# A change to a kernel

A Trainium2 kernel in raw Bass. Each change is traced through the code before it is run; then its result is given, and at the end why.

## The inputs

The reference program's inputs, by name, type and shape:

~~~text
x: float32 [1, 128, 256]
ctx_768: float32 [1, 12544, 192]
L0_xattn_Wq: float32 [256, 256]
L0_xattn_bq: float32 [256]
L0_xattn_Wk: float32 [192, 256]
L0_xattn_bk: float32 [256]
L0_xattn_Wv: float32 [192, 256]
L0_xattn_bv: float32 [256]
L0_xattn_W1: float32 [256, 512]
L0_xattn_b1: float32 [512]
L0_xattn_W2: float32 [512, 256]
L0_xattn_b2: float32 [256]
L0_attn_c_attn_w: float32 [256, 768]
L0_attn_c_attn_b: float32 [768]
L0_attn_c_proj_w: float32 [256, 256]
L0_attn_c_proj_b: float32 [256]
L0_ffn_Wg: float32 [256, 8]
L0_ffn_bg: float32 [8]
L0_ffn_W1: float32 [8, 256, 1024]
L0_ffn_b1: float32 [8, 1024]
L0_ffn_W2: float32 [8, 1024, 256]
L0_ffn_b2: float32 [8, 256]
L1_xattn_Wq: float32 [256, 1024]
L1_xattn_Wk: float32 [192, 1024]
L1_xattn_Wv: float32 [192, 1024]
L1_xattn_Wo: float32 [1024, 256]
L1_xattn_bo: float32 [256]
L1_attn_W: float32 [256, 256]
L1_ffn_router_kernel_DE: float32 [256, 8]
L1_ffn_kernel_gating_EDF: float32 [8, 256, 512]
L1_ffn_kernel_up_EDF: float32 [8, 256, 512]
L1_ffn_kernel_down_EFD: float32 [8, 512, 256]
~~~

## The kernel

This version passes the check below. Parts that the changes do not touch are left out, as marked.

~~~python
from contextlib import ExitStack
import concourse.bass as bass
from concourse import mybir
F32 = mybir.dt.float32
F16 = mybir.dt.float16
ALU = mybir.AluOpType
ACT = mybir.ActivationFunctionType
AX = mybir.AxisListType
P = 128
EPS = 1e-5
EXP_SHIFT = 8 * 0.6931471805599453
class Queue:
    def __init__(self, sem):
        self.sem, self.count, self.steps, self.known = sem, 0, [], {}
    def do(self, build):
        self.steps.append([build, None])
        return self
    def mark(self):
        assert self.steps[-1][1] is None
        self.count += 1
        self.steps[-1][1] = self.sem
        return (self.sem, self.count)
    def wait(self, *tokens):
        for sem, value in tokens:
            if self.known.get(sem.name, 0) < value:
                self.known[sem.name] = value
                self.steps.append([lambda e, s=sem, v=value: e.wait_ge(s, v), "wait"])
        return self
    def settle(self):
        token = self.mark()
        self.wait(token)
        return token
    def run(self, engine):
        for build, sem in self.steps:
            ins = build(engine)
            if sem is not None and sem != "wait":
                ins.then_inc(sem, 1)
class Landing:
    def __init__(self, sem):
        self.sem, self.total = sem, 0
    def load(self, queue, out, in_):
        self.total += 16
        queue.steps.append([lambda e, o=out, i=in_, s=self.sem: e.dma_start(o, i).then_inc(s, 16), "wait"])
        return (self.sem, self.total)
def perceiver_kernel(nc, d, out):
    _, N_TOK, D = d["x"].shape
    _, M, C = d["ctx_768"].shape
    H = 16
    NE = d["L0_ffn_Wg"].shape[1]
# ... lines 50 to 52 left out
    NT = M // P
    CH = 7
    NCH = NT // CH
    assert NT % CH == 0
    CW = CH * C
    VS = 32.0
    MAXC = 448
    MAXB = 2
    NMAX = M // (MAXC * MAXB)
    assert NMAX * MAXC * MAXB == M
    DIRECT = (2, 5, 8, 11)
    CB_ROW = C - P
    R_ROW, C_ROW, K_C = 64, 66, 68
    ctx = ExitStack()
    with ctx:
        def sb(name, shape, dt):
            return ctx.enter_context(nc.sbuf_tensor(name, shape, dt))
        def sem(name):
            return ctx.enter_context(nc.semaphore(name))
# ... lines 72 to 74 left out
        ctxT_c = sb("ctxT_c", [P, M], F16)
        q_all = sb("q_all", [P, 5, H * P], F16)
        q_a_hi, q_a_lo, q_b, q_c, q_m = (q_all[:, n, :] for n in range(5))
        scratch = q_all[:, :, :].rearrange("p a b -> p (a b)").bitcast(F32)
        p16 = sb("p16", [P, 4, 8 * P], F16)
        stage = sb("stage", [P, 2 * CW + 2 * CW], F32)
        ctx32 = stage[:, 0:2 * CW].rearrange("p (s n) -> p s n", s=2)
        ctx16 = stage[:, 2 * CW:4 * CW].bitcast(F16).rearrange("p (s t c) -> p s t c", s=2, t=CH)
        tail = stage[:, 4096:4 * CW]
        bias2 = tail[0:8, 0:D]
        wg = tail[:, 256:272].rearrange("p (a n) -> p a n", a=2)
        bias_rows = tail[0:8, 784:784 + D]
        wv16 = sb("wv16", [P, 4, 1024], F16)
        v16 = sb("v16", [P, 2, 8 * 130], F16)
        W = sb("W", [P, 9744], F32)
        x = sb("x_tok", [P, D], F32)
        xn = sb("xn", [P, D], F32)
        xnT = sb("xnT", [P, 2, P], F32)
        att = sb("att", [P, 1024], F32)
        ident = sb("ident", [P, P], F32)
        ident16 = sb("ident16", [P, P], F16)
# ... lines 96 to 102 left out
        ps = ctx.enter_context(nc.psum_tensor("ps", [P, 8, 512], F32))
        def row_select(n):
            return ident[0:8, n:n + 1].to_broadcast([8, P])
        pe, act, dve, pool, sp = (Queue(sem(f"{n}_done")) for n in ("pe", "act", "dve", "pool", "sp"))
        ld_x = Landing(sem("ld_x"))
        ld_bias = Landing(sem("ld_bias"))
        ld_w = Landing(sem("ld_w"))
        ld_w2 = Landing(sem("ld_w2"))
        ld_exp = [Landing(sem(f"ld_exp{n}")) for n in range(3)]
        ld_ctx = [Landing(sem(f"ld_ctx{n}")) for n in range(2)]
        ld_rows = Landing(sem("ld_rows"))
        st_out = Landing(sem("st_out"))
        def mm(out, lhsT, rhs, start, stop, **kw):
            pe.do(lambda e: e.matmul(out, lhsT, rhs, start=start, stop=stop, **kw))
        def tp(out, in_, idt):
            pe.do(lambda e: e.transpose(out, in_, idt))
        def copy(q, out, in_):
            if q is act:
                q.do(lambda e: e.copy(out, in_))
            else:
                q.do(lambda e: e.tensor_copy(out, in_))
        def tt(q, out, a, b, op):
            q.do(lambda e: e.tensor_tensor(out, a, b, op))
        def ts(q, out, a, s1, s2, op0, op1=None):
            if op1 is None:
                q.do(lambda e: e.tensor_scalar(out, a, s1, None, op0))
            else:
                q.do(lambda e: e.tensor_scalar(out, a, s1, s2, op0, op1))
        def reduce(out, in_, axis, op):
            return dve.do(lambda e: e.tensor_reduce(out, in_, axis, op))
        def reciprocal(out, in_):
            return dve.do(lambda e: e.reciprocal(out, in_))
        def exp(out, in_, scale=1.0):
            act.do(lambda e: e.activation(out, in_, ACT.Exp, scale=scale))
        def scaled(out, in_):
            act.do(lambda e: e.mul(out, in_, VS))
        def clear(out, value):
            dve.do(lambda e: e.memset(out, value))
        def gelu(out, in_, bias):
            act.do(lambda e: e.activation(out, in_, ACT.Gelu_apprx_tanh, bias=bias))
        def weigh(y, w):
            dve.do(lambda e: e.scalar_tensor_tensor(out=x[:, :], in0=y, scalar=w, in1=x[:, :],
                                                    op0=ALU.mult, op1=ALU.add))
        def bc(ap, axis, shape):
            return ap.unsqueeze(axis).to_broadcast(shape)
        def layernorm(ready, bank=0):
            stats, mv, rstd = small[:, 0:6], small[:, 6:8], small[:, 8:9]
            dve.wait(*ready)
            dve.do(lambda e: e.bn_stats(stats, x[:, :])).settle()
            dve.do(lambda e: e.bn_aggr(mv, stats)).settle()
            ts(dve, rstd, mv[:, 1:2], EPS, None, ALU.add)
            var_ready = dve.mark()
            pool.wait(var_ready)
            tt(pool, rstd, rstd, minus_half[:, :], ALU.pow)
            rstd_ready = pool.mark()
            dve.wait(rstd_ready)
            ts(dve, xn[:, :], x[:, :], mv[:, 0:1], rstd, ALU.subtract, ALU.mult)
            normed = dve.mark()
            pe.wait(normed)
            for i in range(2):
                tp(ps[:, bank, i * P:(i + 1) * P], xn[:, i * P:(i + 1) * P], ident[:, :])
            turned = pe.mark()
            act.wait(turned)
            copy(act, xnT[:, :, :], ps[:, bank, 0:2 * P].rearrange("p (a b) -> p a b", a=2))
            return act.mark()
        def residual(y, ready):
            dve.wait(ready)
            tt(dve, x[:, :], y, x[:, :], ALU.add)
            return dve.settle()
        def transpose_act(src, n, dst, ready, bank, idt=None):
            pe.wait(*ready)
            for i in range(n):
                tp(ps[:, bank + i // 4, (i % 4) * P:(i % 4 + 1) * P], src[:, i * P:(i + 1) * P], ident[:, :])
            turned = pe.mark()
            act.wait(turned)
            nb = -(-n // 4)
            w = min(n, 4) * P
            copy(act, dst.rearrange("p (b i) q -> p b (i q)", b=nb), ps[:, bank:bank + nb, 0:w])
            return act.mark()
# ... lines 182 to 196 left out
        for t, n, w in ((head16, 8, 16), (head64, 2, 64)):
            pool.do(lambda e, t=t, n=n, w=w: e.affine_select(
                out=t[:, :], in_=t[:, :], compare_op=ALU.is_ge, fill=0.0, base=w - 1,
                pattern=[[w, n]], channel_multiplier=-1))
        pool.do(lambda e: e.affine_select(out=lower[:, :, :], in_=lower[:, :, :], compare_op=ALU.is_ge,
                                          fill=0.0, base=-1, pattern=[[1, NE], [-1, NE]],
                                          channel_multiplier=0))
        constants = pool.mark()
        dve.do(lambda e: e.memset(ctxT_c[CB_ROW:P, :], 1.0))
        dve.do(lambda e: e.memset(q_c[CB_ROW:P, :], 0.0))
        dve.do(lambda e: e.memset(q_m[CB_ROW:P, :], 0.0))
        col_in = att[:, 0:P]
        dve.do(lambda e: e.memset(col_in, 0.0))
        blank = dve.mark()
        dve.wait(constants)
        copy(dve, ident16[:, :], ident[:, :])
        ident16_ready = dve.mark()
        x_in = ld_x.load(sp, x[:, :], d["x"][0])
        sp.wait(blank)
        CL, row = {}, 0
        for name, n in (("L0_xattn_bq", 2), ("L0_xattn_bk", 2), ("L0_xattn_bv", 2), ("L0_xattn_b1", 4),
                        ("L0_attn_c_attn_b", 4)):
            CL[name] = row
# ... lines 220 to 226 left out
        def col(name, i):
            return cols[:, CL[name] + i:CL[name] + i + 1]
        pe.wait(constants, biases_in)
        tp(ps[:, 7, 0:P], col_in, ident[:, :])
        turned = pe.mark()
        act.wait(turned)
        copy(act, cols[:, :], ps[:, 7, 0:P])
        cols_ready = act.mark()
        pe.wait(cols_ready)
        dve.wait(cols_ready)
        def wview(off, a, b):
            return W[:, off:off + a * b].rearrange("p (a b) -> p a b", a=a)
        def by_rows(region, a, n):
            return region[:, 0:a * n].rearrange("p (a n) -> p a n", a=a)
        def load_blocks(landing, region, src):
            a, n = src.shape[0] // P, src.shape[1]
            return landing.load(sp, by_rows(region, a, n), src.rearrange("(a p) n -> p a n", p=P))
        def load_split(landing, region, src):
            n = src.shape[1]
            landing.load(sp, region[:, 0:n], src[0:P, :])
            return landing.load(sp, region[0:CB_ROW, n:2 * n], src[P:C, :])
        class XA:
            pass
        L0 = XA()
        L0.dh, L0.hp, L0.mask, L0.scale = 16, 8, head16, 0.25
        L0.wq, L0.wk, L0.wkT = W[:, 0:512], W[:, 512:1024], W[:, 1024:1536]
        L0.wv = W[:, 1536:2048]
        L0.inner = H * L0.dh
        L0.rows = W[0:1, 0:1024]
        L1 = XA()
        L1.dh, L1.hp, L1.mask, L1.scale = 64, 2, head64, 0.125
        L1.wq, L1.wk, L1.wkT = W[:, 0:2048], W[:, 2048:4096], W[:, 4096:6144]
        L1.wv, L1.wo = stage[:, 0:2048], stage[:, 2048:4096]
        L1.inner = H * L1.dh
        L1.rows = stage[0:1, 0:1024]
        W1_OFF, W2_OFF = 2048, 3072
        CA_OFF = 4096
        cp = tail[:, 272:784].rearrange("p (a n) -> p a n", a=2)
        load_blocks(ld_w, L0.wq, d["L0_xattn_Wq"])
        l0_proj_in = load_split(ld_w, L0.wk, d["L0_xattn_Wk"])
        ctx_dram = d["ctx_768"][0].rearrange("(p t) c -> p (t c)", p=P)
        split_done = [None, None]
        read_done = [None, None]
        halves = {}
        HI_BANK, B_BANK, LO_BANK = (0, 1), (2, 3), 4
        def split_chunk(c):
            slot = c % 2
            if split_done[slot]:
                sp.wait(split_done[slot])
            landed = ld_ctx[slot].load(sp, ctx32[:, slot, :], ctx_dram[:, c * CW:(c + 1) * CW])
            whole = ctx32[:, slot, :].rearrange("p (t c) -> p t c", t=CH)
            hi, lo = ctx16[:, slot, :, 0:C], ctx16[:, slot, :, C:2 * C]
            act.wait(landed)
            if read_done[slot]:
                act.wait(read_done[slot])
            copy(act, hi, whole)
            hi_ready = act.mark()
            low = dve
            low.wait(landed, hi_ready)
            if read_done[slot]:
                low.wait(read_done[slot])
            tt(low, lo, whole, hi, ALU.subtract)
            halves[c] = split_done[slot] = low.mark()
        evac = {}
        def turn_chunk(c):
            slot = c % 2
            banks = (HI_BANK[c % 2], B_BANK[c % 2], LO_BANK)
            hi, b, lo = (ps[:, n, :].bitcast(F16) for n in banks)
            pe.wait(halves[c], ident16_ready)
            if c >= 2:
                pe.wait(*evac[c - 2][0:2])
            for t in range(CH):
                s = slice(t * P, (t + 1) * P)
                tp(hi[:, s], ctx16[:, slot, t, 0:P], ident16[:, :])
            hi_turned = pe.mark()
            for t in range(CH):
                s = slice(t * P, (t + 1) * P)
                tp(b[0:CB_ROW, s], ctx16[:, slot, t, P:C], ident16[:, :])
                tp(b[CB_ROW:P, s], ctx16[:, slot, t, C + P:2 * C], ident16[:, :])
            b_turned = pe.mark()
            if c >= 1:
                pe.wait(evac[c - 1][2])
            for t in range(CH):
                s = slice(t * P, (t + 1) * P)
                tp(lo[:, s], ctx16[:, slot, t, C:C + P], ident16[:, :])
            read_done[slot] = lo_turned = pe.mark()
            s, w = slice(c * CH * P, (c + 1) * CH * P), CH * P
            act.wait(hi_turned)
            copy(act, ctxT_a_hi[:, s], hi[:, 0:w])
            hi_out = act.mark()
            dve.wait(b_turned)
            copy(dve, ctxT_b[:, s], b[:, 0:w])
            b_out = dve.mark()
            dve.wait(lo_turned)
            copy(dve, ctxT_a_lo[:, s], lo[:, 0:w])
            lo_out = dve.mark()
            pool.wait(b_out, blank)
            copy(pool, ctxT_c[0:CB_ROW, s], ctxT_b[0:CB_ROW, s])
            evac[c] = (hi_out, b_out, lo_out, pool.mark())
        def split_wv(L, ready):
            n = L.inner
            wvA, wvB = L.wv[:, 0:n], L.wv[0:CB_ROW, n:2 * n]
            act.wait(ready)
            scaled(wvA, wvA)
            scaled(wvB, wvB)
            got = act.mark()
            dve.wait(got)
            copy(dve, wv16[:, 0, 0:n], wvA)
            copy(dve, wv16[0:CB_ROW, 2, 0:n], wvB)
            copy(dve, wv16[CB_ROW:P, 2, 0:n], wvB)
            dve.settle()
            tt(dve, wv16[:, 1, 0:n], wvA, wv16[:, 0, 0:n], ALU.subtract)
            tt(dve, wv16[0:CB_ROW, 3, 0:n], wvB, wv16[0:CB_ROW, 2, 0:n], ALU.subtract)
            for b in range(2):
                v4 = v_tile(L, b)
                clear(v4[:, :, L.dh:L.dh + 1], 1.0)
                clear(v4[:, :, L.dh + 1:L.dh + 2], 0.0)
            return dve.mark()
        def v_tile(L, b):
            w = 2 * L.dh + 2
            return v16[:, b, 0:8 * w].rearrange("p (h c) -> p h c", h=8)
        def fold_queries(L, wq_ready, bq, bk, xnT_ready, banks):
            nI = L.inner // P
            hp = L.hp
            wq, wkT = by_rows(L.wq, 2, L.inner), by_rows(L.wkT, nI, 256)
            wkA, wkB = L.wk[:, 0:L.inner], L.wk[0:CB_ROW, L.inner:2 * L.inner]
            qT = p16[:, 0, 0:2 * P].bitcast(F32)
            spread = p16[:, 1:3, :].rearrange("p a b -> p (a b)").bitcast(F32)[:, 0:hp * P].rearrange(
                "p (h q) -> p h q", h=hp)
            qbank = banks[0][2]
            pe.wait(wq_ready, constants, xnT_ready)
            wkT_out = []
            for i in range(0, nI, 2):
                bank = banks[(i // 2) % len(banks)][0]
                if i // 2 >= len(banks):
                    pe.wait(wkT_out[-len(banks)])
                for j in range(2):
                    tp(ps[:, bank, j * C:j * C + P], wkA[:, (i + j) * P:(i + j + 1) * P], ident[:, :])
                    tp(ps[:, bank, j * C + P:(j + 1) * C], wkB[:, (i + j) * P:(i + j + 1) * P],
                       ident[0:CB_ROW, 0:CB_ROW])
                turned = pe.mark()
                act.wait(turned)
                src = ps[:, bank, 0:2 * C].rearrange("p (j c) -> p j c", j=2)
                copy(act, wkT[:, i:i + 2, 0:C], src)
                copy(act, wkT[:, i:i + 2, C:256], src[:, :, P:C])
                wkT_out.append(act.mark())
                yield
            pe.wait(wkT_out[-1], xnT_ready)
            folded, q_free, spread_free, rows_in = [], None, None, None
            for i in range(nI):
                if q_free:
# ... lines 378 to 394 left out
                for j in range(0, hp, 4):
# ... lines 396 to 400 left out
                    if n >= len(banks):
                        pe.wait(folded[n - len(banks)])
                    rhs = spread[:, j:j + nh, :]
                    mm(ps[:, bank_a, 0:w], wkT[:, i, 0:P], rhs, True, True)
# ... lines 405 to 409 left out
                    s = slice((i * hp + j) * P, (i * hp + j + nh) * P)
                    act.wait(got)
                    copy(act, q_a_hi[:, s], ps[:, bank_a, 0:w])
                    copy(act, q_b[:, s], ps[:, bank_b, 0:w])
                    hi_ready = act.mark()
                    dve.wait(hi_ready)
                    tt(dve, q_a_lo[:, s], ps[:, bank_a, 0:w], q_a_hi[:, s], ALU.subtract)
                    tt(dve, q_c[0:CB_ROW, s], ps[0:CB_ROW, bank_b, 0:w], q_b[0:CB_ROW, s], ALU.subtract)
                    copy(dve, q_m[0:CB_ROW, s], q_b[0:CB_ROW, s])
                    if bk:
                        chi, clo = (att[0:1, n * 256:(n + 1) * 256].bitcast(F16) for n in range(2))
                        if rows_in:
                            dve.wait(rows_in)
                        copy(dve, chi, ps[0:1, bank_c, 0:w])
                        dve.settle()
# ... lines 425 to 427 left out
                    if bk:
                        sp.wait(done)
                        for q in (q_c, q_m):
                            for r, part in ((C_ROW, chi), (C_ROW + 1, clo)):
# ... lines 432 to 434 left out
            if rows_in:
                pe.wait(rows_in)
            L.folded = folded[-1]
        def attend(L, q_free=()):
            mpart = small[:, 64:64 + H * (len(DIRECT) + 1)].rearrange("p (h s) -> p h s", h=H)
            mx = small[:, 192:192 + H]
            BLK = MAXC * MAXB
# ... lines 442 to 445 left out
            taken = [L.folded] * 4
            total_copied = 0
            rows_in = []
            def shift_rows(g):
                m = mx[:, 8 * g:8 * g + 8]
                reduce(m, mpart[:, 8 * g:8 * g + 8, :], AX.X, ALU.max).settle()
                ts(dve, m, m, -1.0, EXP_SHIFT, ALU.mult, ALU.add)
                shift_ready = dve.mark()
                n = (8 * g + 8) * NMAX % 4
                pe.wait(shift_ready, left[n])
                for j in range(8):
                    tp(ps[0:1, 2 * n + j // 4, (j % 4) * P:(j % 4 + 1) * P], m[:, j:j + 1], ident[:, :])
                turned = pe.mark()
                hi, lo = (L.rows[:, k * 512:(k + 1) * 512].bitcast(F16) for k in range(2))
                row = ps[0:1, 2 * n:2 * n + 2, :].rearrange("p a b -> p (a b)")
                dve.wait(turned, *rows_in)
                copy(dve, hi, row)
                dve.settle()
                tt(dve, lo, row, hi, ALU.subtract)
                left[n] = dve.mark()
                sp.wait(left[n])
                for k, part in enumerate((hi, lo)):
                    landed = ld_rows.load(sp, q_c[R_ROW + k:R_ROW + k + 1, 1024 * g:1024 * (g + 1)], part)
                return landed
            for h in range(H):
                hs = slice(h * P, (h + 1) * P)
                n_copied, n_direct = 0, 0
                for s in range(NMAX):
                    half = (h * NMAX + s) % 4
                    if left[half]:
                        pe.wait(left[half])
                    for b in range(MAXB):
                        k0 = (s * MAXB + b) * MAXC
# ... lines 479 to 509 left out
                    tt(dve, running[:, 0:w], running[:, 0:w], running[:, w:2 * w], ALU.max)
                    dve.settle()
                reduce(mpart[:, h, n_direct:n_direct + 1], running[:, 0:w], AX.X, ALU.max).settle()
                if h % 8 == 7:
                    rows_in.append(shift_rows(h // 8))
            dh, vw = L.dh, 2 * L.dh + 2
            per_bank = 512 // vw if dh == 64 else 8
            V_BANK, O_BANK = 4, 5
            gw = 8 * dh
            def out_cols(h):
                o = (h % per_bank) * vw
                return ps[:, O_BANK + h // per_bank, o:o + vw]
# ... lines 522 to 524 left out
            p_free = [None, None]
            pe.wait(L.wv_ready, *left)
            act.wait(*taken)
            S_BANKS = (0, 1, 2, 3) if L is L1 else (0, 1, 2, 3, 6, 7)
            att_ready = None
            for g in range(2):
                pe.wait(rows_in[g])
                pending = None
                for t in range(NT + 1):
                    if t < NT:
                        b = t % 2
# ... lines 536 to 549 left out
                        for j in range(2):
                            bank = S_BANKS[unit % len(S_BANKS)]
                            unit += 1
                            if bank in sc_free:
                                pe.wait(sc_free[bank])
                            for n, (key, q, wv) in enumerate(terms):
                                rhs = q[0:key.shape[0], g * 1024 + j * 512:g * 1024 + (j + 1) * 512]
# ... lines 557 to 565 left out
                            if j == 0:
# ... lines 567 to 572 left out
                                v_free = dve.mark()
                            dve.wait(exped)
                            tt(dve, plo, ps[:, bank, :], phi, ALU.subtract)
                            sc_free[bank] = low = dve.mark()
                    if pending is not None:
                        pb, pready, pt = pending
                        pe.wait(*pready)
                        if pt == 0 and att_ready:
# ... lines 581 to 605 left out
                    tt(dve, a, a, bc(i, 2, [P, nh, dh]), ALU.mult)
                att_ready = dve.settle()
            return (att_ready,)
        split_chunk(0)
        xnT_ready = layernorm((x_in,), 5)
        steps = fold_queries(L0, l0_proj_in, "L0_xattn_bq", "L0_xattn_bk", xnT_ready, ((5, 6, 7),))
        for c in range(NCH):
            if c + 1 < NCH:
                split_chunk(c + 1)
            if c == 1:
                load_split(ld_w2, L0.wv, d["L0_xattn_Wv"])
                load_blocks(ld_w2, W[:, W1_OFF:], d["L0_xattn_W1"])
                load_blocks(ld_w2, W[:, W2_OFF:], d["L0_xattn_W2"])
# ... lines 619 to 621 left out
        for _ in steps:
            pass
        L0.wv_ready = split_wv(L0, l0_rest_in)
        EXPERT0 = (stage[:, 0:4096], W[:, 5632:9728], W[:, 0:4096])
        def load_expert0(e, *free):
            region = EXPERT0[e % 3]
            sp.wait(*free)
            load_blocks(ld_exp[e % 3], region[:, 0:2048], d["L0_ffn_W1"][e])
            return load_blocks(ld_exp[e % 3], region[:, 2048:4096], d["L0_ffn_W2"][e])
        chunks_read = (halves[NCH - 1], halves[NCH - 2], halves[NCH - 3], read_done[0], read_done[1])
        sp.wait(*chunks_read)
        dve.wait(*chunks_read)
        clear(bias_rows, 0.0)
        sp.wait(dve.settle())
        BR = {}
        for n, (name, lo_, w) in enumerate((("L0_xattn_b2", 0, D), ("L0_attn_c_attn_b", 2 * D, D),
# ... lines 638 to 645 left out
        loaded = [load_expert0(0), load_expert0(1)]
        pe.wait(*evac[NCH - 2], *evac[NCH - 1])
        att_ready = attend(L0)
        attT = scratch[:, 0:2 * P].rearrange("p (a q) -> p a q", a=2)
# ... lines 650 to 654 left out
        turned = pe.mark()
        dve.wait(turned)
        for i in range(2):
            ts(dve, attT[:, i, :], ps[:, 0, i * P:(i + 1) * P], col("L0_xattn_bv", i), None, ALU.add)
        ready = dve.mark()
        pe.wait(ready)
        w1, w2 = wview(W1_OFF, 2, 512), wview(W2_OFF, 4, D)
        for f in range(4):
            for a in range(2):
                mm(ps[:, 1, f * P:(f + 1) * P], w1[:, a, f * P:(f + 1) * P], attT[:, a, :], a == 0, a == 1)
        ready = pe.mark()
        dve.wait(ready)
        for f in range(4):
            ts(dve, hT[:, f, :], ps[:, 1, f * P:(f + 1) * P], col("L0_xattn_b1", f), 0.0, ALU.add, ALU.max)
        ready = dve.mark()
        pe.wait(ready)
        for f in range(4):
            mm(ps[:, 2, 0:D], hT[:, f, :], w2[:, f, :], f == 0, False)
# ... lines 673 to 675 left out
        xnT_ready = layernorm(())
# ... lines 677 to 681 left out
        prob = scratch[:, 2816:2816 + 2048].rearrange("p (h q) -> p h q", h=H)
        pe.wait(xnT_ready)
        for n in range(4):
            for a in range(2):
# ... lines 686 to 714 left out
        def by4(t):
            return t.rearrange("p (b j) -> p b j", b=4)
# ... lines 717 to 722 left out
        exped = act.mark()
        dve.wait(exped)
        reduce(tot, prob, AX.X, ALU.add).settle()
        reciprocal(tot, tot).settle()
        pe.wait(exped)
        for h in range(H):
            tp(ps[:, h // 4, (h % 4) * P:(h % 4 + 1) * P], prob[:, h, :], ident[:, :])
        turned = pe.mark()
        act.wait(turned)
        copy(act, probT[:, 0:8, :].rearrange("p (b j) q -> p b (j q)", b=2), ps[:, 0:2, :])
        t1 = act.mark()
        dve.wait(turned)
        copy(dve, probT[:, 8:16, :].rearrange("p (b j) q -> p b (j q)", b=2), ps[:, 2:4, :])
        t2 = dve.mark()
# ... lines 737 to 739 left out
        ready = pe.mark()
        dve.wait(ready)
        tt(dve, att[:, 0:D].rearrange("p (h d) -> p h d", h=H), ps[:, 4, 0:D].rearrange("p (h d) -> p h d", h=H),
           bc(tot, 2, [P, H, 16]), ALU.mult)
        ready = dve.mark()
# ... lines 745 to 749 left out
        x_ready = residual(ps[:, 6, 0:D], pe.mark())
        def gate(logits, ready, second_softmax):
            pr, w, mxe, tot = small[:, 240:248], small[:, 248:256], small[:, 256:257], small[:, 257:258]
            rank = small[:, 264:272]
            grid, eq = small[:, 272:336], small[:, 336:400]
            g3, q3 = (t.rearrange("p (e j) -> p e j", e=NE) for t in (grid, eq))
            dve.wait(ready)
            reduce(mxe, logits, AX.X, ALU.max).settle()
            ts(dve, pr, logits, mxe, None, ALU.subtract)
# ... lines 759 to 797 left out
        xnT_ready = layernorm(())
        pe.wait(xnT_ready)
        for a in range(2):
            mm(ps[:, 1, 0:NE], xnT[:, a, :], wg[:, a, :], a == 0, False)
# ... lines 802 to 814 left out
        NF = F0 // P
        hT2 = [scratch[:, 2048 * 0 + 1024 * n:1024 * (n + 1)].rearrange("p (f q) -> p f q", f=NF) for n in range(2)]
        h_free, y_free, hidden = [None, None], [None, None], [None, None]
        def hidden0(e_):
            b = e_ % 2
            w1 = by_rows(EXPERT0[e_ % 3][:, 0:2048], 2, F0)
            pe.wait(loaded[e_])
            if hidden[b]:
                pe.wait(hidden[b])
            for k in range(NF // 4):
                bank = 2 + 2 * b + k
                for j in range(4):
                    f = 4 * k + j
                    for a in range(2):
                        mm(ps[:, bank, j * P:(j + 1) * P], w1[:, a, f * P:(f + 1) * P], xnT[:, a, :], a == 0, a == 1)
                summed = pe.mark()
                act.wait(summed)
                if h_free[b]:
                    act.wait(h_free[b])
                for j in range(4):
                    gelu(hT2[b][:, 4 * k + j, :], ps[:, bank, j * P:(j + 1) * P], col("L0_ffn_b1", e_ * NF + 4 * k + j))
            hidden[b] = act.mark()
        def down0(e_):
            b = e_ % 2
            w2 = by_rows(EXPERT0[e_ % 3][:, 2048:4096], NF, D)
            pe.wait(hidden[b])
            if y_free[b]:
                pe.wait(y_free[b])
            for f in range(NF):
                mm(ps[:, 6 + b, 0:D], hT2[b][:, f, :], w2[:, f, :], f == 0, f == NF - 1)
            y = pe.mark()
            h_free[b] = y
            dve.wait(y)
            weigh(ps[:, 6 + b, 0:D], w_e[:, e_:e_ + 1])
            y_free[b] = dve.settle()
        for e_ in range(NE + 1):
            if e_ < NE:
                hidden0(e_)
            if e_:
                down0(e_ - 1)
                done = h_free[(e_ - 1) % 2]
                if e_ + 2 < NE:
                    loaded.append(load_expert0(e_ + 2, done))
                elif e_ + 2 == NE:
                    sp.wait(done)
                    load_blocks(ld_w, L1.wq, d["L1_xattn_Wq"])
                    l1_proj_in = load_split(ld_w, L1.wk, d["L1_xattn_Wk"])
                elif e_ + 1 == NE:
                    sp.wait(done)
                    load_split(ld_w2, L1.wv, d["L1_xattn_Wv"])
                    l1_wv_in = load_blocks(ld_w2, L1.wo, d["L1_xattn_Wo"])
        x_ready = y_free[(NE - 1) % 2]
        xnT_ready = layernorm(())
        dve.do(lambda e: e.memset(q_c[CB_ROW:P, :], 0.0))
        dve.do(lambda e: e.memset(q_m[CB_ROW:P, :], 0.0)).settle()
        act.wait((dve.sem, dve.count))
        for _ in fold_queries(L1, l1_proj_in, None, None, xnT_ready, ((2, 3, 4), (5, 6, 7))):
            pass
        L1.wv_ready = split_wv(L1, l1_wv_in)
        EXPERT1 = (W[:, 0:3072], W[:, 3072:6144], W[:, 6656:9728])
        wa, wr = by_rows(W[:, 6144:6656], 2, D), by_rows(W[:, 9728:], 2, NE)
        def load_expert1(e, *free):
            region = EXPERT1[e % 3]
            sp.wait(*free)
            load_blocks(ld_exp[e % 3], region[:, 0:1024], d["L1_ffn_kernel_gating_EDF"][e])
            load_blocks(ld_exp[e % 3], region[:, 1024:2048], d["L1_ffn_kernel_up_EDF"][e])
            return load_blocks(ld_exp[e % 3], region[:, 2048:3072], d["L1_ffn_kernel_down_EFD"][e])
        sp.wait(L1.folded)
        load_blocks(ld_bias, W[:, 6144:6656], d["L1_attn_W"])
        gate_in = load_blocks(ld_bias, W[:, 9728:], d["L1_ffn_router_kernel_DE"])
# ... lines 885 to 895 left out
        xnT_ready = layernorm(())
        prob, mask = scratch[:, 0:128], scratch[:, 128:256]
        mx, tot, vac, spr = small[:, 16:17], small[:, 17:18], small[:, 18:19], small[:, 19:20]
        wsum = small[:, 20:22]
        pe.wait(xnT_ready)
        for a in range(2):
            mm(ps[:, 1, 0:P], xnT[:, a, :], xnT[:, a, :], a == 0, a == 1)
# ... lines 903 to 947 left out
        xnT_ready = layernorm(())
        pe.wait(xnT_ready, gate_in)
        for a in range(2):
            mm(ps[:, 1, 0:NE], xnT[:, a, :], wr[:, a, :], a == 0, a == 1)
        w_e = gate(ps[:, 1, 0:NE], pe.mark(), True)
        fuse = [scratch[:, 1024 * n:1024 * n + NF1 * P].rearrange("p (f q) -> p f q", f=NF1) for n in range(2)]
        sig = [scratch[:, 1024 * n + 512:1024 * n + 512 + NF1 * P] for n in range(2)]
        h_free, y_free, fused = [None, None], [None, None], [None, None]
        def hidden1(e_):
# ... lines 957 to 969 left out
            act.wait(made[0])
            if fused[b]:
                act.wait(fused[b])
            exp(sig[b], gp, scale=-1.0)
            exped = act.mark()
            dve.wait(exped)
            ts(dve, sig[b], sig[b], 1.0, None, ALU.add)
            dve.settle()
            reciprocal(sig[b], sig[b]).settle()
            tt(dve, sig[b], gp, sig[b], ALU.mult)
            dve.settle()
            dve.wait(made[1])
            if h_free[b]:
                dve.wait(h_free[b])
# ... lines 984 to 998 left out
        for e_ in range(NE + 1):
            if e_ < NE:
                hidden1(e_)
            if e_:
                down1(e_ - 1)
                if e_ + 2 < NE:
                    loaded.append(load_expert1(e_ + 2, h_free[(e_ - 1) % 2]))
        sp.wait(y_free[(NE - 1) % 2])
        sp.wait(st_out.load(sp, out[0], x[:, :]))
        block = ctx.enter_context(nc.Block())
        block.tensor(pe.run)
# ... lines 1010 to 1013 left out
_OUTS = [((1, 128, 256), "float32")]
def kernel(**inputs):
# ... lines 1016 to 1021 left out
    for name in inputs:
        a = _np.ascontiguousarray(inputs[name])
        arrays[f"in_{name}_dram"] = a
        args[name] = nc.dram_tensor(f"in_{name}_dram", a.shape, _mybir.dt.from_np(a.dtype), kind="ExternalInput").ap()
    shape, dtype = _OUTS[0]
    out = nc.dram_tensor("out_0_dram", shape, _mybir.dt.from_np(_np.dtype(dtype)), kind="ExternalOutput").ap()
# ... lines 1028 to 1031 left out
~~~

## The check

Each version is built for the chip and then run in the instruction-level simulator with its race detector on. The run must end, and the outputs must be finite and agree with the reference within bounds. A version can fail by a data race, a semaphore race, a deadlock, NaN or inf, wrong values, a read of memory that it has not written, or a refusal by the build. The simulator fills memory that was never written with NaN and refuses most reads of bytes that still belong to an earlier tile.

## Change 1, to the kernel above

~~~diff
--- before.py
+++ after.py
@@ -1,4 +1,5 @@
 from contextlib import ExitStack
+import numpy as np
 import concourse.bass as bass
 from concourse import mybir
 F32 = mybir.dt.float32
@@ -9,6 +10,7 @@
 P = 128
 EPS = 1e-5
 EXP_SHIFT = 8 * 0.6931471805599453
+ONES16 = float(np.array([0x3C003C00], np.uint32).view(np.float32)[0])
 class Queue:
     def __init__(self, sem):
         self.sem, self.count, self.steps, self.known = sem, 0, [], {}
@@ -77,9 +79,9 @@
         q_a_hi, q_a_lo, q_b, q_c, q_m = (q_all[:, n, :] for n in range(5))
         scratch = q_all[:, :, :].rearrange("p a b -> p (a b)").bitcast(F32)
         p16 = sb("p16", [P, 4, 8 * P], F16)
-        stage = sb("stage", [P, 2 * CW + 2 * CW], F32)
-        ctx32 = stage[:, 0:2 * CW].rearrange("p (s n) -> p s n", s=2)
-        ctx16 = stage[:, 2 * CW:4 * CW].bitcast(F16).rearrange("p (s t c) -> p s t c", s=2, t=CH)
+        stage = sb("stage", [P, 4 * CW], F32)
+        ctx16 = [stage[:, n * CW:(n + 1) * CW].bitcast(F16).rearrange("p (t c) -> p t c", t=CH)
+                 for n in range(4)]
         tail = stage[:, 4096:4 * CW]
         bias2 = tail[0:8, 0:D]
         wg = tail[:, 256:272].rearrange("p (a n) -> p a n", a=2)
@@ -87,6 +89,7 @@
         wv16 = sb("wv16", [P, 4, 1024], F16)
         v16 = sb("v16", [P, 2, 8 * 130], F16)
         W = sb("W", [P, 9744], F32)
+        ctx32 = [W[:, 5632 + n * CW:5632 + (n + 1) * CW] for n in range(3)]
         x = sb("x_tok", [P, D], F32)
         xn = sb("xn", [P, D], F32)
         xnT = sb("xnT", [P, 2, P], F32)
@@ -109,7 +112,7 @@
         ld_w = Landing(sem("ld_w"))
         ld_w2 = Landing(sem("ld_w2"))
         ld_exp = [Landing(sem(f"ld_exp{n}")) for n in range(3)]
-        ld_ctx = [Landing(sem(f"ld_ctx{n}")) for n in range(2)]
+        ld_ctx = [Landing(sem(f"ld_ctx{n}")) for n in range(3)]
         ld_rows = Landing(sem("ld_rows"))
         st_out = Landing(sem("st_out"))
         def mm(out, lhsT, rhs, start, stop, **kw):
@@ -134,12 +137,12 @@
             return dve.do(lambda e: e.reciprocal(out, in_))
         def exp(out, in_, scale=1.0):
             act.do(lambda e: e.activation(out, in_, ACT.Exp, scale=scale))
-        def scaled(out, in_):
-            act.do(lambda e: e.mul(out, in_, VS))
-        def clear(out, value):
-            dve.do(lambda e: e.memset(out, value))
+        def clear(q, out, value):
+            q.do(lambda e: e.memset(out, value))
         def gelu(out, in_, bias):
             act.do(lambda e: e.activation(out, in_, ACT.Gelu_apprx_tanh, bias=bias))
+        def silu(out, in_):
+            act.do(lambda e: e.activation(out, in_, ACT.Silu))
         def weigh(y, w):
             dve.do(lambda e: e.scalar_tensor_tensor(out=x[:, :], in0=y, scalar=w, in1=x[:, :],
                                                     op0=ALU.mult, op1=ALU.add))
@@ -201,10 +204,11 @@
         pool.do(lambda e: e.affine_select(out=lower[:, :, :], in_=lower[:, :, :], compare_op=ALU.is_ge,
                                           fill=0.0, base=-1, pattern=[[1, NE], [-1, NE]],
                                           channel_multiplier=0))
-        constants = pool.mark()
-        dve.do(lambda e: e.memset(ctxT_c[CB_ROW:P, :], 1.0))
-        dve.do(lambda e: e.memset(q_c[CB_ROW:P, :], 0.0))
-        dve.do(lambda e: e.memset(q_m[CB_ROW:P, :], 0.0))
+        constants = pool.settle()
+        for t in (q_c, q_m):
+            pool.do(lambda e, t=t: e.memset(t[CB_ROW:P, :].bitcast(F32), 0.0))
+        pool.do(lambda e: e.memset(ctxT_c[CB_ROW:P, :].bitcast(F32), ONES16))
+        rows_blank = pool.settle()
         col_in = att[:, 0:P]
         dve.do(lambda e: e.memset(col_in, 0.0))
         blank = dve.mark()
@@ -212,7 +216,7 @@
         copy(dve, ident16[:, :], ident[:, :])
         ident16_ready = dve.mark()
         x_in = ld_x.load(sp, x[:, :], d["x"][0])
-        sp.wait(blank)
+        sp.wait(blank, rows_blank)
         CL, row = {}, 0
         for name, n in (("L0_xattn_bq", 2), ("L0_xattn_bk", 2), ("L0_xattn_bv", 2), ("L0_xattn_b1", 4),
                         ("L0_attn_c_attn_b", 4)):
@@ -265,31 +269,27 @@
         load_blocks(ld_w, L0.wq, d["L0_xattn_Wq"])
         l0_proj_in = load_split(ld_w, L0.wk, d["L0_xattn_Wk"])
         ctx_dram = d["ctx_768"][0].rearrange("(p t) c -> p (t c)", p=P)
-        split_done = [None, None]
-        read_done = [None, None]
-        halves = {}
+        landed, halves = {}, {}
+        turned = {}
         HI_BANK, B_BANK, LO_BANK = (0, 1), (2, 3), 4
+        def load_chunk(c):
+            if c >= 3:
+                sp.wait(halves[c - 3])
+            landed[c] = ld_ctx[c % 3].load(sp, ctx32[c % 3], ctx_dram[:, c * CW:(c + 1) * CW])
         def split_chunk(c):
-            slot = c % 2
-            if split_done[slot]:
-                sp.wait(split_done[slot])
-            landed = ld_ctx[slot].load(sp, ctx32[:, slot, :], ctx_dram[:, c * CW:(c + 1) * CW])
-            whole = ctx32[:, slot, :].rearrange("p (t c) -> p t c", t=CH)
-            hi, lo = ctx16[:, slot, :, 0:C], ctx16[:, slot, :, C:2 * C]
-            act.wait(landed)
-            if read_done[slot]:
-                act.wait(read_done[slot])
+            whole = ctx32[c % 3].rearrange("p (t c) -> p t c", t=CH)
+            hi, lo = ctx16[c % 4][:, :, 0:C], ctx16[c % 4][:, :, C:2 * C]
+            act.wait(landed[c])
+            if c >= 4:
+                act.wait(turned[c - 4])
             copy(act, hi, whole)
             hi_ready = act.mark()
-            low = dve
-            low.wait(landed, hi_ready)
-            if read_done[slot]:
-                low.wait(read_done[slot])
-            tt(low, lo, whole, hi, ALU.subtract)
-            halves[c] = split_done[slot] = low.mark()
+            dve.wait(landed[c], hi_ready)
+            tt(dve, lo, whole, hi, ALU.subtract)
+            halves[c] = dve.mark()
         evac = {}
         def turn_chunk(c):
-            slot = c % 2
+            c16 = ctx16[c % 4]
             banks = (HI_BANK[c % 2], B_BANK[c % 2], LO_BANK)
             hi, b, lo = (ps[:, n, :].bitcast(F16) for n in banks)
             pe.wait(halves[c], ident16_ready)
@@ -297,19 +297,19 @@
                 pe.wait(*evac[c - 2][0:2])
             for t in range(CH):
                 s = slice(t * P, (t + 1) * P)
-                tp(hi[:, s], ctx16[:, slot, t, 0:P], ident16[:, :])
+                tp(hi[:, s], c16[:, t, 0:P], ident16[:, :])
             hi_turned = pe.mark()
             for t in range(CH):
                 s = slice(t * P, (t + 1) * P)
-                tp(b[0:CB_ROW, s], ctx16[:, slot, t, P:C], ident16[:, :])
-                tp(b[CB_ROW:P, s], ctx16[:, slot, t, C + P:2 * C], ident16[:, :])
+                tp(b[0:CB_ROW, s], c16[:, t, P:C], ident16[:, :])
+                tp(b[CB_ROW:P, s], c16[:, t, C + P:2 * C], ident16[:, :])
             b_turned = pe.mark()
             if c >= 1:
                 pe.wait(evac[c - 1][2])
             for t in range(CH):
                 s = slice(t * P, (t + 1) * P)
-                tp(lo[:, s], ctx16[:, slot, t, C:C + P], ident16[:, :])
-            read_done[slot] = lo_turned = pe.mark()
+                tp(lo[:, s], c16[:, t, C:C + P], ident16[:, :])
+            turned[c] = lo_turned = pe.mark()
             s, w = slice(c * CH * P, (c + 1) * CH * P), CH * P
             act.wait(hi_turned)
             copy(act, ctxT_a_hi[:, s], hi[:, 0:w])
@@ -320,32 +320,36 @@
             dve.wait(lo_turned)
             copy(dve, ctxT_a_lo[:, s], lo[:, 0:w])
             lo_out = dve.mark()
-            pool.wait(b_out, blank)
+            pool.wait(b_out)
             copy(pool, ctxT_c[0:CB_ROW, s], ctxT_b[0:CB_ROW, s])
             evac[c] = (hi_out, b_out, lo_out, pool.mark())
         def split_wv(L, ready):
             n = L.inner
             wvA, wvB = L.wv[:, 0:n], L.wv[0:CB_ROW, n:2 * n]
-            act.wait(ready)
-            scaled(wvA, wvA)
-            scaled(wvB, wvB)
-            got = act.mark()
-            dve.wait(got)
-            copy(dve, wv16[:, 0, 0:n], wvA)
-            copy(dve, wv16[0:CB_ROW, 2, 0:n], wvB)
-            copy(dve, wv16[CB_ROW:P, 2, 0:n], wvB)
-            dve.settle()
-            tt(dve, wv16[:, 1, 0:n], wvA, wv16[:, 0, 0:n], ALU.subtract)
-            tt(dve, wv16[0:CB_ROW, 3, 0:n], wvB, wv16[0:CB_ROW, 2, 0:n], ALU.subtract)
+            pool.wait(ready)
+            ts(pool, wvA, wvA, VS, None, ALU.mult)
+            pool.settle()
+            copy(pool, wv16[:, 0, 0:n], wvA)
+            pool.settle()
+            tt(pool, wv16[:, 1, 0:n], wvA, wv16[:, 0, 0:n], ALU.subtract)
+            pool.settle()
+            ts(pool, wvB, wvB, VS, None, ALU.mult)
+            pool.settle()
+            copy(pool, wv16[0:CB_ROW, 2, 0:n], wvB)
+            pool.settle()
+            tt(pool, wv16[0:CB_ROW, 3, 0:n], wvB, wv16[0:CB_ROW, 2, 0:n], ALU.subtract)
+            pool.settle()
+            copy(pool, wv16[CB_ROW:P, 2, 0:n], wvB)
+            pool.settle()
             for b in range(2):
                 v4 = v_tile(L, b)
-                clear(v4[:, :, L.dh:L.dh + 1], 1.0)
-                clear(v4[:, :, L.dh + 1:L.dh + 2], 0.0)
-            return dve.mark()
+                clear(pool, v4[:, :, L.dh:L.dh + 1], 1.0)
+                clear(pool, v4[:, :, L.dh + 1:L.dh + 2], 0.0)
+            return pool.mark()
         def v_tile(L, b):
             w = 2 * L.dh + 2
             return v16[:, b, 0:8 * w].rearrange("p (h c) -> p h c", h=8)
-        def fold_queries(L, wq_ready, bq, bk, xnT_ready, banks):
+        def fold_queries(L, wq_ready, bq, bk, get_xnT, banks, wk_banks):
             nI = L.inner // P
             hp = L.hp
             wq, wkT = by_rows(L.wq, 2, L.inner), by_rows(L.wkT, nI, 256)
@@ -354,12 +358,14 @@
             spread = p16[:, 1:3, :].rearrange("p a b -> p (a b)").bitcast(F32)[:, 0:hp * P].rearrange(
                 "p (h q) -> p h q", h=hp)
             qbank = banks[0][2]
-            pe.wait(wq_ready, constants, xnT_ready)
+            pe.wait(wq_ready, constants)
+            if L is L0:
+                pe.wait(get_xnT())
             wkT_out = []
             for i in range(0, nI, 2):
-                bank = banks[(i // 2) % len(banks)][0]
-                if i // 2 >= len(banks):
-                    pe.wait(wkT_out[-len(banks)])
+                bank = wk_banks[(i // 2) % len(wk_banks)]
+                if i // 2 >= len(wk_banks):
+                    pe.wait(wkT_out[-len(wk_banks)])
                 for j in range(2):
                     tp(ps[:, bank, j * C:j * C + P], wkA[:, (i + j) * P:(i + j + 1) * P], ident[:, :])
                     tp(ps[:, bank, j * C + P:(j + 1) * C], wkB[:, (i + j) * P:(i + j + 1) * P],
@@ -371,7 +377,7 @@
                 copy(act, wkT[:, i:i + 2, C:256], src[:, :, P:C])
                 wkT_out.append(act.mark())
                 yield
-            pe.wait(wkT_out[-1], xnT_ready)
+            pe.wait(wkT_out[-1], get_xnT())
             folded, q_free, spread_free, rows_in = [], None, None, None
             for i in range(nI):
                 if q_free:
@@ -446,27 +452,29 @@
             taken = [L.folded] * 4
             total_copied = 0
             rows_in = []
-            def shift_rows(g):
+            def shift_rows(g, banks, *free):
                 m = mx[:, 8 * g:8 * g + 8]
                 reduce(m, mpart[:, 8 * g:8 * g + 8, :], AX.X, ALU.max).settle()
                 ts(dve, m, m, -1.0, EXP_SHIFT, ALU.mult, ALU.add)
                 shift_ready = dve.mark()
-                n = (8 * g + 8) * NMAX % 4
-                pe.wait(shift_ready, left[n])
+                pe.wait(shift_ready, *free)
                 for j in range(8):
-                    tp(ps[0:1, 2 * n + j // 4, (j % 4) * P:(j % 4 + 1) * P], m[:, j:j + 1], ident[:, :])
+                    tp(ps[0:1, banks[j // 4], (j % 4) * P:(j % 4 + 1) * P], m[:, j:j + 1], ident[:, :])
                 turned = pe.mark()
                 hi, lo = (L.rows[:, k * 512:(k + 1) * 512].bitcast(F16) for k in range(2))
-                row = ps[0:1, 2 * n:2 * n + 2, :].rearrange("p a b -> p (a b)")
-                dve.wait(turned, *rows_in)
-                copy(dve, hi, row)
+                dve.wait(turned, L.wv_ready, *rows_in)
+                for k, bank in enumerate(banks):
+                    copy(dve, hi[:, 512 * k:512 * (k + 1)], ps[0:1, bank, :])
                 dve.settle()
-                tt(dve, lo, row, hi, ALU.subtract)
-                left[n] = dve.mark()
-                sp.wait(left[n])
+                for k, bank in enumerate(banks):
+                    s = slice(512 * k, 512 * (k + 1))
+                    tt(dve, lo[:, s], ps[0:1, bank, :], hi[:, s], ALU.subtract)
+                out = dve.mark()
+                sp.wait(out)
                 for k, part in enumerate((hi, lo)):
                     landed = ld_rows.load(sp, q_c[R_ROW + k:R_ROW + k + 1, 1024 * g:1024 * (g + 1)], part)
-                return landed
+                rows_in.append(landed)
+                return out
             for h in range(H):
                 hs = slice(h * P, (h + 1) * P)
                 n_copied, n_direct = 0, 0
@@ -510,11 +518,13 @@
                     tt(dve, running[:, 0:w], running[:, 0:w], running[:, w:2 * w], ALU.max)
                     dve.settle()
                 reduce(mpart[:, h, n_direct:n_direct + 1], running[:, 0:w], AX.X, ALU.max).settle()
-                if h % 8 == 7:
-                    rows_in.append(shift_rows(h // 8))
+                if h == 8:
+                    n = (h + 1) * NMAX % 4
+                    left[n] = shift_rows(0, (MAXB * n, MAXB * n + 1), left[n])
             dh, vw = L.dh, 2 * L.dh + 2
             per_bank = 512 // vw if dh == 64 else 8
             V_BANK, O_BANK = 4, 5
+            ROW_BANKS = (O_BANK, 7)
             gw = 8 * dh
             def out_cols(h):
                 o = (h % per_bank) * vw
@@ -525,11 +535,11 @@
             p_free = [None, None]
             pe.wait(L.wv_ready, *left)
             act.wait(*taken)
-            S_BANKS = (0, 1, 2, 3) if L is L1 else (0, 1, 2, 3, 6, 7)
+            S_BANKS = (0, 1, 2, 3) if L is L1 else (0, 1, 2, 3, 6)
             att_ready = None
             for g in range(2):
+                pending = None
                 pe.wait(rows_in[g])
-                pending = None
                 for t in range(NT + 1):
                     if t < NT:
                         b = t % 2
@@ -574,6 +584,8 @@
                             dve.wait(exped)
                             tt(dve, plo, ps[:, bank, :], phi, ALU.subtract)
                             sc_free[bank] = low = dve.mark()
+                    if g == 0 and t == 1:
+                        pe.wait(shift_rows(1, ROW_BANKS))
                     if pending is not None:
                         pb, pready, pt = pending
                         pe.wait(*pready)
@@ -606,13 +618,18 @@
                     tt(dve, a, a, bc(i, 2, [P, nh, dh]), ALU.mult)
                 att_ready = dve.settle()
             return (att_ready,)
+        for c in range(3):
+            load_chunk(c)
         split_chunk(0)
+        split_chunk(1)
         xnT_ready = layernorm((x_in,), 5)
-        steps = fold_queries(L0, l0_proj_in, "L0_xattn_bq", "L0_xattn_bk", xnT_ready, ((5, 6, 7),))
+        steps = fold_queries(L0, l0_proj_in, "L0_xattn_bq", "L0_xattn_bk", lambda: xnT_ready, ((5, 6, 7),), (5,))
         for c in range(NCH):
-            if c + 1 < NCH:
-                split_chunk(c + 1)
-            if c == 1:
+            if c + 2 < NCH:
+                split_chunk(c + 2)
+            if c + 3 < NCH:
+                load_chunk(c + 3)
+            if c == 4:
                 load_split(ld_w2, L0.wv, d["L0_xattn_Wv"])
                 load_blocks(ld_w2, W[:, W1_OFF:], d["L0_xattn_W1"])
                 load_blocks(ld_w2, W[:, W2_OFF:], d["L0_xattn_W2"])
@@ -628,10 +645,10 @@
             sp.wait(*free)
             load_blocks(ld_exp[e % 3], region[:, 0:2048], d["L0_ffn_W1"][e])
             return load_blocks(ld_exp[e % 3], region[:, 2048:4096], d["L0_ffn_W2"][e])
-        chunks_read = (halves[NCH - 1], halves[NCH - 2], halves[NCH - 3], read_done[0], read_done[1])
+        chunks_read = (halves[NCH - 1], turned[NCH - 1])
         sp.wait(*chunks_read)
         dve.wait(*chunks_read)
-        clear(bias_rows, 0.0)
+        clear(dve, bias_rows, 0.0)
         sp.wait(dve.settle())
         BR = {}
         for n, (name, lo_, w) in enumerate((("L0_xattn_b2", 0, D), ("L0_attn_c_attn_b", 2 * D, D),
@@ -850,6 +867,11 @@
         for e_ in range(NE + 1):
             if e_ < NE:
                 hidden0(e_)
+            else:
+                steps = fold_queries(L1, l1_proj_in, None, None, lambda: xnT_ready,
+                                     ((2, 3, 4), (5, 6, 7)), (0, 1))
+                for _ in range(L1.inner // P // 2):
+                    next(steps)
             if e_:
                 down0(e_ - 1)
                 done = h_free[(e_ - 1) % 2]
@@ -864,11 +886,11 @@
                     load_split(ld_w2, L1.wv, d["L1_xattn_Wv"])
                     l1_wv_in = load_blocks(ld_w2, L1.wo, d["L1_xattn_Wo"])
         x_ready = y_free[(NE - 1) % 2]
-        xnT_ready = layernorm(())
-        dve.do(lambda e: e.memset(q_c[CB_ROW:P, :], 0.0))
-        dve.do(lambda e: e.memset(q_m[CB_ROW:P, :], 0.0)).settle()
-        act.wait((dve.sem, dve.count))
-        for _ in fold_queries(L1, l1_proj_in, None, None, xnT_ready, ((2, 3, 4), (5, 6, 7))):
+        xnT_ready = layernorm((), 2)
+        clear(dve, q_c[CB_ROW:P, :].bitcast(F32), 0.0)
+        clear(dve, q_m[CB_ROW:P, :].bitcast(F32), 0.0)
+        act.wait(dve.settle())
+        for _ in steps:
             pass
         L1.wv_ready = split_wv(L1, l1_wv_in)
         EXPERT1 = (W[:, 0:3072], W[:, 3072:6144], W[:, 6656:9728])
@@ -970,14 +992,8 @@
             act.wait(made[0])
             if fused[b]:
                 act.wait(fused[b])
-            exp(sig[b], gp, scale=-1.0)
-            exped = act.mark()
-            dve.wait(exped)
-            ts(dve, sig[b], sig[b], 1.0, None, ALU.add)
-            dve.settle()
-            reciprocal(sig[b], sig[b]).settle()
-            tt(dve, sig[b], gp, sig[b], ALU.mult)
-            dve.settle()
+            silu(sig[b], gp)
+            dve.wait(act.mark())
             dve.wait(made[1])
             if h_free[b]:
                 dve.wait(h_free[b])
~~~

### Trace

1. Hunks in order.
- numpy import and `ONES16`.
- `stage` becomes four f16 slots `ctx16[0..3]`; `ctx32` becomes three slots in `W` from 5632; `ld_ctx` gets three semaphores.
- `scaled` goes, `clear` takes a queue, `silu` is new.
- The memsets of `q_c`, `q_m`, `ctxT_c` rows 64:128 move to pool as F32.
- `load_chunk`, `split_chunk`, `turn_chunk` are re-indexed.
- `split_wv` moves to pool.
- `fold_queries` takes `get_xnT` and `wk_banks`.
- `shift_rows` takes banks; group 0 runs at `h == 8`, group 1 at `g == 0 and t == 1` on banks 5 and 7; `S_BANKS` of L0 loses 7.
- The chunk loop prefetches deeper; `chunks_read` shrinks.
- L1's wkT transposes move ahead of the last `down0`; a layernorm moves to bank 2.
- `hidden1` uses Silu.

2. Shapes. `R_ROW = 64` equal to `CB_ROW` gives C = 192, so CW = 7·192 = 1344. `ctx32` ends at 5632 + 4032 = 9664, below 9744. One `ctx16` slot is 2688 f16 = 7·384. `stage` keeps 5376 columns. In W, c_attn at `CA_OFF` 4096 would take 2·768 = 1536 columns and end at 5632, just below `ctx32`. No memory grows.

3. Do the constants reach their readers? 0x3C003C00 is a finite fp32, so the memset stores f16 1.0 twice per word. 64 rows of 2048 f16 become 1024 words. `rows_blank = pool.settle()` follows, and `sp.wait(blank, rows_blank)` precedes every later row DMA into `q_c` and `q_m`. PE reads `ctxT_c` after `pe.wait(*evac[NCH - 2], *evac[NCH - 1])`, whose pool marks come after the settle. DVE fold writes touch rows 0:64 only. Dropping `blank` from pool's wait is covered because the memset of `ctxT_c` is now pool's own and settled.

4. Chunk loop, with NCH = 14 (M = 12544). Before it: loads 0, 1, 2 and splits 0, 1. Trip c=0: split 2, load 3 after `halves[0]`, into slot 0. DVE's low pass waits `hi_ready`, so `halves[0]` covers ACT's read too. Trip c=2: split 4 waits `turned[0]`, which exists, and rewrites ctx16[0]; DVE's write inherits that through `hi_ready`. Trip c=4: split 6 waits `turned[2]`, load 7 after `halves[4]`. Trips 12, 13: turns only. Each `ld_ctx` semaphore is incremented again only after both waiters of its previous value passed, through `halves[c - 3]`.

5. Can these waits close a cycle? Split c+2 on ACT needs turn c-2, which needs evacuations of chunks c-4 and c-3, all issued earlier on ACT and DVE. SP stalls at `halves[c]`, and the loads for x, wq, wk are ahead of it. No cycle.

6. `turned = {}` shares its name with outer `turned = pe.mark()`. The printed rebinding after `attend(L0)` comes after the last `turn_chunk` and after `chunks_read`. `fold_queries` and `layernorm` assign their own locals. The dict survives as long as needed.

7. Reuse of the regions. Expert 1 loads over W[5632:9728] after SP waits `halves[NCH - 1]`, later on DVE than every earlier half. Expert 0 and `tail` overwrite `stage` after `turned[NCH - 1]`, which follows all PE reads; the writers came before `halves[NCH - 1]`. Two waits suffice for the removed ones.

8. `split_wv` on pool: every dependent pair has a settle between. The copy from rows 0:64 to rows 64:128 crosses cores, and it sits behind a settle. Operands are all SBUF. For L1, does pool overwrite `wv16` or `v16` still read by L0's attention? `l1_wv_in` comes from DMAs issued after `sp.wait(done)` on a PE mark of expert 6, later than that attention. PE waits `L.wv_ready` before use. `L1.rows` aliases `L1.wv` in `stage`; `dve.wait(turned, L.wv_ready, *rows_in)` closes that.

9. Group 0 of `shift_rows`: NMAX = 14, n = 126 % 4 = 2, banks 4 and 5. PE waits the old `left[2]`; the next block, number 126, is also half 2 and waits the new `left[2]`. The transposes read `mx` columns 0:8, whose heads are finished. The DMA writes `q_c` columns 0:1024, and `pe.wait(rows_in[g])` precedes group 0's scores.

10. Group 1: banks 5 and 7. PE waited `*left` before the second phase, so both are free. At t=1 no PV has run yet: the pending block for pt=0 comes after `pe.wait(shift_rows(1, ROW_BANKS))`. L0 no longer scores in bank 7; L1 scores in 0 to 3 and uses V bank 4. Does stale accumulation state harm bank 5? The PSUM page says a first matmul with `first_mm` clears bits for the bank; the PV start flags are in left-out lines. The max phase already dirtied that bank under the old code too, so the transposes add no new kind of state.
The row buffer is reused after `rows_in[0]`, and the DMA writes columns 1024:2048 while g=0 reads below 1024. `rows_in[1]` exists before g=1. DVE reaches the reduce after t=1's subtracts, which depend on scores PE issued earlier, so there is no deadlock.

11. Early L1 transposes. At e_ = NE, wk is at W[2048:4096], with `l1_proj_in` set at e_ = NE-2. With NE = 8, expert 7 lives in W[5632:9728]. `L1.wkT` is W[4096:6144], overlapping 5632:6144. Is that still read? It is expert 7's W1 part, read by `hidden0(7)`, whose matmuls precede the transposes on PE; the skill's TensorE page states matmuls complete in program order, and ACT waits `turned`. `down0(7)` reads W[7680:9728], clear of the write. NE is inferred; the wq and wk loads into W[0:4096] need expert NE-3 in region 2, which 8 meets.

12. Banks 0 and 1 held the gate and layernorm; PE's `y_free` waits come after the DVE gate. Third transpose pair, i=4, waits `wkT_out[-2]`, the first; i=6 waits the second. Four `next` calls reach the fourth yield of nI = 8. The resume calls `get_xnT()` after the new layernorm, so the lambda returns the new token. Layernorm's bank 2 held expert 6's hidden sums; PE waited `hidden[0]` in `down0(6)`. The q clears touch fp32 columns 3072:5120 of scratch, beyond `hT2`; ACT waits the settle.

13. `silu(sig[b], gp)` equals gp/(1+exp(-gp)). ACT still waits `made[0]` and `fused[b]`; DVE waits ACT's mark before using `sig`. ACT's read of gp is covered by DVE's later mark. The end of `hidden1` is partly left out, as is `fold_queries`; nothing printed there still needs `exped`. ScalarE's listed functions include Silu.

14. Weighing: no fault has been found. The riskiest new access is ACT's wkT write over expert 7's W1, closed by `act.wait(turned)` behind `hidden0(7)`; next is bank 5 in group 1, closed by `pe.wait(shift_rows(1, ROW_BANKS))`. Residual doubt rests on Silu's accuracy and the cross-partition pool copy. The forecast is that it passes.

Verdict before the run: it passes the check (chance of passing: 82 in 100).

### Result

The version passed the check.

## Why change 1 passed

A near version failed with a data race:

~~~text
PsumBankConflict: PSUM bank conflict (core 0): PE WRITE(ps) and the earlier Activation READ(ps) both use PSUM bank 0, partitions 0-31, and nothing orders them: the earlier instruction is Activation instruction #1062 and engine PE is only synchronized with Activation instructions through #1060.
Prior Instruction I-18541 : ACT TensorCopy out=[dt.float32@W_set+5312:[[9744, 128], [256, 2], [1, 64]]] in=[dt.float32@ps_set+128:[[4096, 128], [192, 2], [1, 64]]]  update:S[act_done]++1
[cut]
~~~

From that version to this one:

~~~diff
--- before.py
+++ after.py
@@ -887,5 +887,5 @@
                     l1_wv_in = load_blocks(ld_w2, L1.wo, d["L1_xattn_Wo"])
         x_ready = y_free[(NE - 1) % 2]
-        xnT_ready = layernorm(())
+        xnT_ready = layernorm((), 2)
         clear(dve, q_c[CB_ROW:P, :].bitcast(F32), 0.0)
         clear(dve, q_m[CB_ROW:P, :].bitcast(F32), 0.0)
~~~

The place that could most easily have broken is PSUM bank 0 around the early L1 key transposes. With `wk_banks` equal to `(0, 1)`, the four `next(steps)` calls use banks 0, 1, 0, 1. ACT empties each bank into `wkT`. PE waits for the first copies at i=4 and for the second at i=6. It takes the third and fourth only at `pe.wait(wkT_out[-1], get_xnT())`, after the next layernorm's transposes.

The near version kept `layernorm(())`, whose default is bank 0. Its message shows an ACT read of bank 0 writing W+5312. That is 4096 + 4·256 + 192, the second copy of pair i=4, instruction #1062. PE is synchronized only through #1060, which fits the wait on the second pair. The PE write is likely the layernorm transpose; the message does not print that instruction.

`layernorm((), 2)` moves the write to bank 2. That bank last held expert 6's hidden sums, and `down0` of expert 6 has PE wait `hidden[b]`, the mark after the gelus.

The deciding rule, from the message and the PSUM page: two engines on one bank and partitions need an order. Before the change, layernorm preceded all L1 transposes, which used banks 2 and 5.

The trace in hindsight. The forecast was right. Step 12 carries the decisive part: bank 2 is free because PE waited `hidden[0]` in `down0(6)`. It does not ask why bank 0 would be unsafe: the i=4 copy has no PE wait before layernorm. Step 14 therefore ranks other accesses as riskiest, the wkT write over expert 7's W1 and bank 5. One detail of step 8 is false: the pool copy from rows 0:64 to rows 64:128 does not cross cores, because the Q7 cores are counted from each operand's start partition, so one core reads a row and writes its copy. The settle before it does no harm. Step 2's c_attn width, and M and NE in steps 4, 9 and 11, follow from the input shapes: M = 12544 and NE = 8. Steps 10 and 13 lean partly on left-out lines (PV start flags, the end of `hidden1`). The pass settles, for the simulator, step 14's doubts on Silu's accuracy and the pool copy's values; it settles nothing about the chip.

To carry over. When PSUM-using work is moved ahead of another user of its banks, list for each bank the last evacuating read and find the wait that orders it before the next PE write. A ring of two banks leaves its last two evacuations unwaited until a later explicit wait.
